# A change to a kernel

A Trainium2 kernel in raw Bass. Each change is traced through the code before it is run; then its result is given, and at the end why.

## The inputs

The reference program's inputs, by name, type and shape:

~~~text
x: float32 [12500, 128]
src: int32 [400000]
dst: int32 [400000]
edge_type_201: int32 [400000]
edge_type_8: int32 [400000]
L0_gnn_w1: float32 [8, 128, 128]
L0_gnn_sl1: float32 [128, 128]
L0_gnn_b1: float32 [128]
L0_gnn_w2: float32 [8, 128, 128]
L0_gnn_sl2: float32 [128, 128]
L0_gnn_b2: float32 [128]
L1_gnn_weight: float32 [128, 128]
L1_gnn_alpha: float32 [201, 1]
L1_gnn_bias: float32 [128]
~~~

## The kernel

This version passes the check below. Parts that the changes do not touch are left out, as marked.

~~~python
from contextlib import ExitStack
import concourse.bass as bass
from concourse import mybir
P = 128
WIN = 256
BLOCK = 19
LOOKAHEAD = 2
RING = 4
EPS = 1e-5
REST = 3
FAR = 1 << 20
def split(n, most=8192):
    for unit in (16, 10, 5, 2, 1):
        for rows in range(unit, n + 1, unit):
            if n % rows == 0 and n // rows <= most:
                return rows, n // rows
def build(nc, x, src, dst, etype, rel, w1, sl1, b1, w2, sl2, b2, weight, alpha, bias, out):
    fp32, i32, i16 = mybir.dt.float32, mybir.dt.int32, mybir.dt.int16
    ALU = mybir.AluOpType
    ACT = mybir.ActivationFunctionType
    NODES, D = x.shape
    EDGES = src.shape[0]
    R = w1.shape[0]
    TYPES = alpha.shape[0]
    TILES = -(-NODES // P)
    TAIL = NODES - (TILES - 1) * P
    CHUNKS = EDGES // P
    WINS = -(-NODES // WIN)
    VISITS = -(-(CHUNKS + WINS - 1) // BLOCK) * BLOCK
    BLOCKS = VISITS // BLOCK
    VT = -(-VISITS // P)
    HALF = (EDGES - NODES) // 2
    COLS = TILES * P
    assert TILES % 2 == 0 and TILES >= 4 and D == P and EDGES % P == 0 and VT >= 3 and WINS * WIN >= NODES
    GROUPS = [(g, min(5, BLOCK - g)) for g in range(0, BLOCK, 5)]
    NG = len(GROUPS)
    STEP_AT = [BLOCK // 3, BLOCK // 3 + 1, BLOCK // 3 + 2, BLOCK // 3 + 3, BLOCK - 2, BLOCK - 1]
    STEPS = len(STEP_AT)
    LATE = GROUPS[-1][0]
    FOLLOW = [BLOCK // 5, BLOCK // 2]
    LR = max(r for r in range(1, P + 1) if CHUNKS % r == 0)
    LC = CHUNKS // LR
    TAB = R * D
    HT = TAB // 2
    xt1 = nc.dram_tensor("xt1", (COLS * R, D), fp32, kind="Internal").ap()
    xt2 = nc.dram_tensor("xt2", ((COLS + P) * R, D), fp32, kind="Internal").ap()
    h2_d = nc.dram_tensor("h2_d", (COLS + P, D), fp32, kind="Internal").ap()
    row_d = nc.dram_tensor("row_d", (EDGES,), i32, kind="Internal").ap()
    tet_d = nc.dram_tensor("tet_d", (EDGES,), i32, kind="Internal").ap()
    last_d = nc.dram_tensor("last_d", (CHUNKS,), i32, kind="Internal").ap()
    base_d = nc.dram_tensor("base_d", (VT * P,), i32, kind="Internal").ap()
    with ExitStack() as ctx:
        def sb(name, shape, dt=fp32):
            return ctx.enter_context(nc.sbuf_tensor(name, shape, dt))
        def sem(name):
            return ctx.enter_context(nc.semaphore(name))
        x_res = sb("x_res", [P, TILES + 1, D])
        agg = sb("agg", [P, COLS + P])
        tables = sb("tables", [P, 4, VT * P])
        place_t, index_t, type_t, rtype_t = (tables[:, a, :] for a in range(4))
        base_t = sb("base_t", [1, VT * P], i32)
# ... lines 62 to 77 left out
        last_sb = sb("last_sb", [P, LC], i32)
# ... lines 79 to 87 left out
        base_r = sb("base_r", [P, P], i32)
# ... lines 89 to 94 left out
        stats = sb("stats", [P, TILES, 6])
        mean = sb("mean", [P, TILES])
        gap = sb("gap", [P, TILES])
        var = sb("var", [P, TILES])
        std = sb("std", [P, TILES])
        rstd = sb("rstd", [P, TILES])
        nmr = sb("nmr", [P, TILES])
# ... lines 102 to 127 left out
        bank = [ctx.enter_context(nc.psum_tensor(f"bank{i}", [P, 512], fp32)) for i in range(8)]
        last_b = index_t[0:WINS, 0:CHUNKS].bitcast(i32)
        last_f = place_t[0:WINS, 0:CHUNKS]
        below_o = type_t[0:WINS, 0:CHUNKS]
        here = agg[:, 0:CHUNKS].bitcast(i32)
        after = agg[:, CHUNKS:2 * CHUNKS].bitcast(i32)
        descends = agg[:, 0:CHUNKS]
        source_e = agg[:, 2 * CHUNKS:3 * CHUNKS].bitcast(i32)
        rel_e = rtype_t[:, 0:CHUNKS].bitcast(i32)
        reached = type_t[:, 0:VT * (WINS - 1)].rearrange("p (t w) -> p t w", w=WINS - 1)
        assert WINS <= P and 3 * CHUNKS <= COLS and EDGES == P * CHUNKS
        s_end = sem("end_of_destinations_set")
        s_pairs = sem("destination_pairs_loaded")
        s_x = sem("x_loaded")
        s_dst = sem("last_loaded")
        s_last = sem("last_stored")
        s_lastb = sem("last_broadcast")
        s_tet = sem("reverse_types_stored")
        s_w = sem("weights_loaded")
        s_w2 = sem("second_weights_loaded")
# ... lines 148 to 154 left out
        s_diag = sem("window_starts_on_diagonal")
# ... lines 156 to 158 left out
        s_baser = sem("base_rows_written")
        s_based = sem("bases_stored")
        s_base = sem("bases_loaded")
        s_edges = sem("sources_and_relations_loaded")
        s_row = sem("edge_rows_computed")
        s_rowd = sem("edge_rows_stored")
# ... lines 165 to 170 left out
        s_bn = sem("tile_stats_done")
        s_var = sem("variances_ready")
        s_std = sem("std_ready")
        s_norm = sem("norm_factors_ready")
# ... lines 175 to 216 left out
        block = ctx.enter_context(nc.Block())
        def need(eng, s, value):
            if not isinstance(value, int) or value > 0:
                eng.wait_ge(s, value)
        def over_tiles(eng, step):
            step(0, 0)
            step(1, 1)
            with eng.Fori(1, TILES // 2) as i:
                step(i * 2, 0)
                step(i * 2 + 1, 1)
        def lagged(eng, tiles, ahead, behind):
            ahead(0, 0)
            ahead(1, 1)
            behind(0, 0)
            ahead(2, 0)
            behind(1, 1)
            turns = (tiles - 3) // 2
            if turns:
                with eng.Fori(1, turns + 1) as i:
                    ahead(i * 2 + 1, 1)
                    behind(i * 2, 0)
                    ahead(i * 2 + 2, 0)
                    behind(i * 2 + 1, 1)
            for t in range(2 * turns + 2, tiles):
                if t + 1 < tiles:
                    ahead(t + 1, (t + 1) % 2)
                behind(t, t % 2)
        def over_windows(eng, step):
            step(0, 0)
            step(1, 1)
            if WINS >= 4:
                with eng.Fori(1, WINS // 2) as i:
                    step(i * 2, 0)
                    step(i * 2 + 1, 1)
            if WINS % 2:
                step(WINS - 1, 0)
        def follow_rest(eng, many, step, finish=lambda count: None):
            def turns(count):
                with eng.Fori(BLOCKS, BLOCKS + count) as j:
                    step(j)
                finish(count)
            with eng.If(many < 1):
                turns(REST)
            with eng.Else():
                turns(TILES)
        def over_blocks(eng, layer, step):
            step(0, layer * BLOCKS)
            with eng.Fori(1, BLOCKS) as j:
                step(j, j + layer * BLOCKS)
        def cols(t, width=P):
            return bass.ds(t * width, width)
        def half16(t, s):
            return t * 8 + (-8 * s)
        def stored(eng, t, s):
            eng.wait_ge(s_xts[s], half16(t, s))
        @block.sync
        def _(sp):
            cuts = [(TILES - 1) * q // 4 for q in range(5)]
            for a, b in zip(cuts, cuts[1:]):
                sp.dma_start(x_res[:, a:b, :], x[a * P:b * P, :].rearrange("(t p) d -> p t d", p=P)).then_inc(s_x, 16)
            sp.wait_ge(s_zero, 1)
            sp.dma_start(x_res[0:TAIL, TILES - 1, :], x[(TILES - 1) * P:NODES, :]).then_inc(s_x, 16)
            sp.wait_ge(s_dst, 16)
            sp.dma_start(last_d.rearrange("(a b) -> a b", a=LR), last_sb[0:LR, 0:LC]).then_inc(s_last, 16)
            sp.wait_ge(s_last, 16)
            sp.dma_start(last_b, last_d.partition_broadcast(WINS)).then_inc(s_lastb, 16)
            sp.dma_start(w_sb[:, :, :], w1.rearrange("r d e -> d r e")).then_inc(s_w, 16)
            sp.dma_start(sl_sb[:, :], sl1).then_inc(s_w, 16)
            sp.dma_start(weight_sb[:, :], weight).then_inc(s_w, 16)
            with nc.allow_non_contiguous_dma("biases as columns"):
                sp.dma_start(b_col[:, :], b1.rearrange("(d o) -> d o", o=1)).then_inc(s_w, 16)
                sp.dma_start(bias_sb[:, :], bias.partition_broadcast(P)).then_inc(s_w, 16)
                sp.dma_start(alpha_sb[:, :], alpha.rearrange("r o -> (r o)").partition_broadcast(P)).then_inc(s_w, 16)
            sp.wait_ge(s_row, 1)
            sp.dma_start(row_d.rearrange("(p c) -> p c", p=P), source_e).then_inc(s_rowd, 16)
            sp.wait_ge(s_baser, 1)
            sp.dma_start(base_d.rearrange("(t p) -> t p", p=P), base_r[0:VT, :]).then_inc(s_based, 16)
            sp.wait_ge(s_based, 16)
            sp.dma_start(base_t[:, :], base_d.rearrange("(o n) -> o n", o=1)).then_inc(s_base, 16)
            def store_rows(layer, table):
                def step(t, s):
                    done = t + (layer * TILES + 1)
                    need(sp, s_eva, done)
                    need(sp, s_evd, done)
                    rows = table.rearrange("(n r) d -> n (r d)", r=R)
                    sp.dma_start(rows[cols(t), :], xts[:, s, :]).then_inc(s_xts[s], 16)
                over_tiles(sp, step)
# ... lines 304 to 311 left out
            def store_follow(j):
                tile = sp.value_load(tile_r[0:1, bass.ds(j, 1)], min_val=0, max_val=TILES)
                first = sp.snap(tile * P)
                sp.wait_ge(f_out, j * 2 + 2)
                rows = xt2.rearrange("(n r) d -> n (r d)", r=R)
                sp.dma_start(rows[bass.ds(first, P), :], xts[:, 0, :]).then_inc(f_stored, 16)
            with sp.Fori(0, BLOCKS) as j:
                store_follow(j)
# ... lines 320 to 322 left out
            def store_normed(j):
                tile = sp.value_load(tile_r[0:1, bass.ds(j, 1)], min_val=0, max_val=TILES)
                first = sp.snap(tile * P)
                sp.wait_ge(e_h, j + 1)
                sp.dma_start(h2_d[bass.ds(first, P), :], hn[:, 0, :]).then_inc(e_stored, 16)
            with sp.Fori(0, BLOCKS) as j:
                store_normed(j)
            follow_rest(sp, sp.value_load(many_i[0:1, 0:1], min_val=0, max_val=1), store_normed,
                        lambda count: sp.wait_ge(e_stored, 16 * (BLOCKS + count)))
            sp.sem_inc(s_rows3, 1)
            sp.wait_ge(s_final, 1)
            for a, b in zip(cuts, cuts[1:]):
                sp.dma_start(out[a * P:b * P, :].rearrange("(t p) d -> p t d", p=P), x_res[:, a:b, :]).then_inc(s_out, 16)
            sp.dma_start(out[(TILES - 1) * P:NODES, :], x_res[0:TAIL, TILES - 1, :]).then_inc(s_out, 16)
            sp.wait_ge(s_out, 80)
        @block.gpsimd
        def _(pool):
            nc.gpsimd.iota(iota_i[:, :], pattern=[[1, max(WIN, TYPES)]], base=0, channel_multiplier=0).then_inc(s_iota, 1)
            nc.gpsimd.iota(row_i[:, :], pattern=[[0, 1]], base=0, channel_multiplier=1).then_inc(s_iota, 1)
            nc.gpsimd.iota(visit_i[:, :], pattern=[[P, VT]], base=0, channel_multiplier=1).then_inc(s_iota, 1)
            arrays = [a.rearrange("(c p) -> c p", p=P) for a in (dst, row_d, etype, tet_d)]
            pool.wait_ge(s_tet, 48)
            pool.wait_ge(s_rowd, 16)
            pool.wait_ge(s_chunks, 1)
            for t in range(VT):
                for a in range(4):
                    pool.indirect_dma_start(out=tables[:, a, t * P:(t + 1) * P].bitcast(i32), out_offset=None, in_=arrays[a],
                                            in_offset=bass.IndirectOffsetOnAxis(ap=chunk_i[:, t:t + 1], axis=0)
                                            ).then_inc(s_raw, 16)
            def gather_layer(layer, table):
                def step(j, n):
                    for g, (first, size) in enumerate(GROUPS):
                        pool.wait_ge(s_idx, n * NG + (g + 1))
                        need(pool, s_mm, n * BLOCK + (first + size - BLOCK))
                        pool.nop(nofuse=True)
                        for k in range(first, first + size):
                            pool.indirect_dma_start(out=msgs[:, k, :], out_offset=None, in_=table,
                                                    in_offset=bass.IndirectOffsetOnAxis(ap=index_s[:, k:k + 1], axis=0)
                                                    ).then_inc(s_g[g], 16)
                over_blocks(pool, layer, step)
            for s in range(2):
                pool.wait_ge(s_xts[s], 8 * TILES)
            gather_layer(0, xt1)
            pool.wait_ge(s_rows2, 1)
            gather_layer(1, xt2)
            pool.wait_ge(s_rows3, 1)
            gather_layer(2, h2_d)
        @block.scalar
        def _(act):
            with nc.allow_non_contiguous_dma("last destination of each chunk: one column"):
                act.dma_start(last_sb[0:LR, 0:LC],
                             dst.rearrange("(a b p) -> a b p", a=LR, p=P)[:, :, P - 1]).then_inc(s_dst, 16)
            act.dma_start(source_e, src.rearrange("(p c) -> p c", p=P)).then_inc(s_edges, 16)
            act.dma_start(rel_e, rel.rearrange("(p c) -> p c", p=P)).then_inc(s_edges, 16)
            act.dma_start(here, dst.rearrange("(p c) -> p c", p=P)).then_inc(s_pairs, 16)
            act.wait_ge(s_end, 1)
            act.dma_start(after[0:P - 1, :], dst[1:1 + (P - 1) * CHUNKS].rearrange("(p c) -> p c", c=CHUNKS)).then_inc(s_pairs, 16)
            act.dma_start(after[P - 1:P, 0:CHUNKS - 1],
                         dst[1 + (P - 1) * CHUNKS:EDGES].rearrange("(o c) -> o c", o=1)).then_inc(s_pairs, 16)
            for to, frm, n in ((0, HALF, HALF), (HALF, 0, HALF), (2 * HALF, 2 * HALF, NODES)):
                a, _b = split(n)
                act.dma_start(tet_d[to:to + n].rearrange("(a b) -> a b", a=a),
                             etype[frm:frm + n].rearrange("(a b) -> a b", a=a)).then_inc(s_tet, 16)
            act.wait_ge(s_var, 1)
            act.wait_ge(s_const, 1)
            nc.scalar.activation(std[:, :], var[:, :], ACT.Sqrt, bias=eps_c[:, 0:1]).then_inc(s_std, 1)
            act.wait_ge(s_norm, 1)
            def norm_tile(t, s):
                need(act, s_hT, t + (-1))
                nc.scalar.activation(hn[:, s, :], x_res[:, bass.ds(t, 1), :].rearrange("p o d -> p (o d)"), ACT.Relu,
                                     bias=nmr[:, bass.ds(t, 1)], scale=rstd[:, bass.ds(t, 1)]).then_inc(s_hn, 1)
            def evac():
                def step(t, s):
                    act.wait_ge(s_xf, t + 1)
                    if not isinstance(t, int) or t >= 2:
                        stored(act, t, s)
                    nc.scalar.copy(xts[:, s, 0:HT], bank[2 * s][:, 0:HT]).then_inc(s_eva, 1)
                return step
# ... lines 401 to 414 left out
            def convert_rest(t, s):
                need(act, s_tabT, t + (-1))
                nc.scalar.copy(conv[:, s, 1:4, :], tables[:, 1:4, cols(t)].bitcast(i32)).then_inc(s_conva, 1)
            def left_tables(t, s):
                act.wait_ge(s_tabT, t + 1)
                act.wait_ge(s_convd, t + 1)
                nc.scalar.copy(tables[:, 0:2, cols(t)],
                               bank[s][:, 0:2 * P].rearrange("p (a e) -> p a e", a=2)).then_inc(s_taba, 1)
            lagged(act, VT, convert_rest, left_tables)
            def follow_in(j):
                tile = act.value_load(tile_r[0:1, bass.ds(j, 1)], min_val=0, max_val=TILES)
                need(act, f_mm, j * 2)
                nc.scalar.activation(hq[:, :], agg[:, bass.ds(tile * P, P)], ACT.Relu).then_inc(f_in, 1)
            def follow_out(j, half):
                if half == 0:
                    need(act, f_stored, j * 16)
                act.wait_ge(f_mm, j * 2 + (half + 1))
                nc.scalar.copy(xts[:, 0, half * HT:(half + 1) * HT], bank[4 + half][:, 0:HT]).then_inc(f_out, 1)
            def residual_in(j):
                tile = act.value_load(tile_r[0:1, bass.ds(j, 1)], min_val=0, max_val=TILES)
                need(act, e_T, j)
                nc.scalar.activation(hq[:, :], agg[:, bass.ds(tile * P, P)], ACT.Relu).then_inc(e_in, 1)
            def residual_std(j):
                act.wait_ge(e_step, j * STEPS + 4)
                nc.scalar.activation(std_q[:, :], mv_q[:, 1:2], ACT.Sqrt, bias=eps_c[:, 0:1]).then_inc(e_std, 1)
            def residual_norm(j):
                need(act, e_stored, j * 16)
                act.wait_ge(e_step, j * STEPS + STEPS)
                nc.scalar.activation(hn[:, 0, :], sum_q[:, :], ACT.Relu, bias=nmr_q[:, 0:1],
                                     scale=rstd_q[:, 0:1]).then_inc(e_h, 1)
            def final_in(j):
                tile = act.value_load(tile_r[0:1, bass.ds(j, 1)], min_val=0, max_val=TILES)
                need(act, o_mm, j)
                nc.scalar.copy(hq[:, :], agg[:, bass.ds(tile * P, P)]).then_inc(o_in, 1)
            def indices(layer, types=None):
                def keep(j, n, late):
                    a, b = (LATE, BLOCK) if late else (0, LATE)
                    act.wait_ge(s_look, n * BLOCK + b)
                    nc.scalar.copy(types[:, bass.ds(j * BLOCK + a, b - a)], alpha_s[:, a:b]).then_inc(s_alpha[late], 1)
                def step(j, n):
                    for g, (first, size) in enumerate(GROUPS):
                        slots = slice(first, first + size)
                        columns = bass.ds(j * BLOCK + first, size)
                        need(act, s_g[g], n * (16 * size))
                        nc.scalar.copy(index_s[:, slots], (index_t if layer < 2 else index_t.bitcast(i32))[:, columns]
                                       ).then_inc(s_idx, 1)
                        need(act, s_add, n * BLOCK + (first + size - BLOCK))
                        nc.scalar.copy(place_s[:, slots], place_t[:, columns])
                        nc.scalar.copy(type_s[:, slots], (type_t if types is None else types)[:, columns]).then_inc(s_place, 1)
                        if layer == 0 and g >= NG - 2 and not (isinstance(j, int) and j == 0):
                            follow_out(j + (-1), g - (NG - 2))
                        if g >= NG - 2 and types is not None and not (isinstance(j, int) and j == 0):
                            keep(j + (-1), n + (-1), g - (NG - 2))
                        if layer == 1 and g >= NG - 2 and not (isinstance(j, int) and j == 0):
                            (residual_std if g == NG - 2 else residual_norm)(j + (-1))
                    if layer == 0:
                        follow_in(j)
                    if layer == 1:
                        residual_in(j)
                    if layer == 2:
                        final_in(j)
# ... lines 476 to 487 left out
            def rest(j):
                follow_in(j)
                follow_out(j, 0)
                follow_out(j, 1)
            follow_rest(act, act.value_load(many_i[0:1, 0:1], min_val=0, max_val=1), rest)
            def relu_window(w, s):
                nc.scalar.activation(agg[:, cols(w, WIN)], agg[:, cols(w, WIN)], ACT.Relu).then_inc(s_win, 1)
            over_windows(act, relu_window)
            indices(1, rtype_t)
            act.wait_ge(s_add, 2 * VISITS)
            residual_norm(BLOCKS - 1)
            def rest(j):
                residual_in(j)
                residual_std(j)
                residual_norm(j)
# ... lines 503 to 508 left out
        def _(dve):
            count = [0]
            def chain(ins):
                count[0] += 1
                ins.then_inc(s_dve, 1)
                dve.wait_ge(s_dve, count[0])
            nc.vector.memset(x_res[:, TILES - 1:TILES + 1, :], 0.0).then_inc(s_zero, 1)
            nc.vector.memset(after[:, CHUNKS - 1:CHUNKS], FAR).then_inc(s_end, 1)
            nc.vector.memset(ones[:, :], 1.0)
            dve.wait_ge(s_iota, 3)
            nc.vector.tensor_copy(iota_f[:, :], iota_i[:, :])
            nc.vector.tensor_copy(visit_f[:, :], visit_i[:, :])
            chain(nc.vector.tensor_copy(row_f[:, :], row_i[:, :]))
            nc.vector.tensor_scalar(win_first[:, :], row_f[:, :], float(WIN), None, ALU.mult)
            chain(nc.vector.tensor_scalar(ident[:, :], iota_f[:, 0:P], row_f[:, 0:1], None, ALU.is_equal))
            nc.vector.memset(eps_c[:, :], EPS).then_inc(s_const, 1)
            dve.wait_ge(s_x, 80)
            def tile_stats(t):
                nc.vector.bn_stats(stats[:, bass.ds(t, 1), :].rearrange("p o d -> p (o d)"),
                                   x_res[:, bass.ds(t, 1), :].rearrange("p o d -> p (o d)")).then_inc(s_bn, 1)
            def norm_factors(turn):
                dve.wait_ge(s_bn, turn * TILES)
                nc.vector.tensor_tensor(mean[:, :], stats[:, :, 1], stats[:, :, 4], ALU.add)
                nc.vector.tensor_tensor(gap[:, :], stats[:, :, 1], stats[:, :, 4], ALU.subtract)
                chain(nc.vector.tensor_tensor(var[:, :], stats[:, :, 2], stats[:, :, 5], ALU.add))
                nc.vector.tensor_scalar(mean[:, :], mean[:, :], 0.5, None, ALU.mult)
                chain(nc.vector.tensor_tensor(gap[:, :], gap[:, :], gap[:, :], ALU.mult))
                chain(nc.vector.tensor_scalar(gap[:, :], gap[:, :], 0.25, None, ALU.mult))
                nc.vector.scalar_tensor_tensor(var[:, :], var[:, :], 1.0 / D, gap[:, :], ALU.mult, ALU.add).then_inc(s_var, 1)
                dve.wait_ge(s_std, turn)
                chain(nc.vector.reciprocal(rstd[:, :], std[:, :]))
                nc.vector.scalar_tensor_tensor(nmr[:, :], mean[:, :], -1.0, rstd[:, :], ALU.mult, ALU.mult).then_inc(s_norm, 1)
            unroll = max(u for u in range(1, 9) if TILES % u == 0)
            with dve.Fori(0, TILES // unroll) as i:
                for u in range(unroll):
                    tile_stats(i * unroll + u)
            norm_factors(1)
            dve.wait_ge(s_edges, 32)
            nc.vector.scalar_tensor_tensor(source_e, source_e, float(R), rel_e, ALU.mult, ALU.add).then_inc(s_row, 1)
            dve.wait_ge(s_pairs, 48)
            chain(nc.vector.tensor_tensor(descends, after, here, ALU.is_lt))
            nc.vector.reduce_sum(descent_c[:, :], descends, mybir.AxisListType.X).then_inc(s_desc, 1)
            dve.wait_ge(s_desum, 1)
            chain(nc.vector.tensor_scalar(unsorted[:, :], bank[5][:, 0:1], 1.0, None, ALU.min))
            chain(nc.vector.tensor_scalar(unsorted_far[:, :], unsorted[:, :], float(FAR), None, ALU.mult))
            nc.vector.tensor_scalar(step_v[:, :], unsorted_far[:, :], float(WIN), None, ALU.add)
            nc.vector.tensor_copy(unsorted_i[:, :], unsorted[:, :]).then_inc(s_flag, 1)
            dve.wait_ge(s_lastb, 16)
            chain(nc.vector.tensor_copy(last_f, last_b))
            chain(nc.vector.tensor_scalar(below_o, last_f, win_first[0:WINS, 0:1], None, ALU.is_lt, ALU.add,
# ... lines 559 to 561 left out
            nc.vector.tensor_scalar(start_d[0:WINS, :], ident[0:WINS, 0:WINS], start_v[0:WINS, 0:1], None,
                                    ALU.mult).then_inc(s_diag, 1)
            dve.wait_ge(s_spread, 1)
            chain(nc.vector.tensor_copy(start_b[:, :], bank[7][:, 0:WINS]))
# ... lines 566 to 571 left out
            chain(nc.vector.tensor_tensor(first_v[:, :], visit_f[:, :], chunk_v[:, :], ALU.subtract))
            chain(nc.vector.tensor_scalar(first_v[:, :], first_v[:, :], step_v[:, 0:1], None, ALU.mult))
            nc.vector.tensor_copy(chunk_i[:, :], chunk_v[:, :]).then_inc(s_chunks, 1)
            nc.vector.tensor_scalar(base_v[:, :], first_v[:, :], float(WIN * (WINS - 1)), None, ALU.min).then_inc(s_chunks, 1)
            dve.wait_ge(s_baseT, 1)
            nc.vector.tensor_copy(base_r[0:VT, :], bank[6][0:VT, 0:P]).then_inc(s_baser, 1)
            def stationary(t, s):
                dve.wait_ge(s_hT, t + 1)
                need(dve, s_xf, t + (-1))
                nc.vector.tensor_copy(hs[:, s, :], bank[4 + s][:, 0:P]).then_inc(s_hs, 1)
            def evac():
                def step(t, s):
                    dve.wait_ge(s_xf, t + 1)
                    if not isinstance(t, int) or t >= 2:
                        stored(dve, t, s)
                    nc.vector.tensor_copy(xts[:, s, HT:TAB], bank[2 * s + 1][:, 0:HT]).then_inc(s_evd, 1)
                    nc.vector.tensor_scalar(agg[:, cols(t)], bank[6 + s][:, 0:P], b_col[:, 0:1], None,
                                            ALU.add).then_inc(s_ag, 1)
                return step
            dve.wait_ge(s_w, 96)
            dve.wait_ge(s_rowd, 16)
            lagged(dve, TILES, stationary, evac())
            dve.wait_ge(s_raw, VT * 64)
            def convert_places(t, s):
                need(dve, s_tabT, t + (-1))
                nc.vector.tensor_scalar(conv[:, s, 0, :], place_t[:, cols(t)].bitcast(i32), first_v[:, bass.ds(t, 1)], None,
                                        ALU.subtract).then_inc(s_convd, 1)
            def right_tables(t, s):
                dve.wait_ge(s_tabT, t + 1)
                nc.vector.tensor_copy(tables[:, 2:4, cols(t)],
                                      bank[2 + s][:, 0:2 * P].rearrange("p (a e) -> p a e", a=2)).then_inc(s_tabd, 1)
            lagged(dve, VT, convert_places, right_tables)
            nc.vector.memset(alpha_sb[:, 0:1], 0.0)
            nc.vector.memset(agg[:, COLS:COLS + P], 0.0).then_inc(s_const, 1)
            dve.wait_ge(s_const, 2)
            dve.wait_ge(s_base, 16)
            dve.wait_ge(s_taba, VT)
            chain(nc.vector.tensor_scalar(sorted_1[:, :], unsorted[0:1, :], -1.0, 1.0, ALU.mult, ALU.add))
# ... lines 610 to 645 left out
            def final_step(j):
                tile = dve.value_load(tile_r[0:1, bass.ds(j, 1)], min_val=0, max_val=TILES)
                row = x_res[:, bass.ds(tile, 1), :].rearrange("p o d -> p (o d)")
                dve.wait_ge(o_mm, j + 1)
                nc.vector.tensor_tensor(row, row, bank[4][:, 0:P], ALU.add).then_inc(o_add, 1)
            def aggregate(layer, lookup):
                def step(j, n):
                    bases = []
                    def build_onehot(k):
                        if k in [first for first, _ in GROUPS]:
                            g = [first for first, _ in GROUPS].index(k)
                            dve.wait_ge(s_place, n * NG + (g + 1))
                        if layer < 2:
                            ins = nc.vector.tensor_scalar(onehot[:, k % RING, :], iota_f[:, 0:WIN], place_s[:, k:k + 1], None,
                                                          ALU.is_equal)
                        else:
                            ins = nc.vector.tensor_scalar(onehot[:, k % RING, :], iota_f[:, 0:WIN], place_s[:, k:k + 1],
                                                          type_s[:, k:k + 1], ALU.is_equal, ALU.mult)
                        ins.then_inc(s_oh, 1)
                    for k in range(LOOKAHEAD):
                        build_onehot(k)
                    for k in range(BLOCK):
                        if lookup and k in (0, LATE):
                            need(dve, s_alpha[k == LATE], n)
                        for first, size in GROUPS:
                            if k == first:
                                _, values = nc.values_load_multi_w_load_instructions(
                                    base_t[0:1, bass.ds(j * BLOCK + first, size)], engines=[dve.engine],
                                    min_val=0, max_val=WIN * (WINS - 1),
                                    skip_runtime_bounds_check_because="written with a minimum against the last window's first column")
                                bases.extend(values)
                        if k + LOOKAHEAD < BLOCK:
                            build_onehot(k + LOOKAHEAD)
                        need(dve, s_add, n * BLOCK + k)
                        if lookup:
                            nc.vector.scalar_tensor_tensor(look_o[:, k % RING, :], iota_f[:, 0:TYPES], type_s[:, k:k + 1],
                                                           alpha_sb[:, :], ALU.is_equal, ALU.mult,
                                                           accum_out=alpha_s[:, k:k + 1]).then_inc(s_look, 1)
                        if layer == 1 and k in STEP_AT:
                            residual_step(j, STEP_AT.index(k), False)
                        if layer == 2 and k == STEP_AT[0]:
                            final_step(j)
                        dve.wait_ge(s_mm, n * BLOCK + (k + 1))
                        window = agg[:, bass.ds(bases[k], WIN)]
                        nc.vector.tensor_tensor(window, window, bank[k % RING][:, 0:WIN], ALU.add).then_inc(s_add, 1)
                def general(j, n):
                    dve.wait_ge(g_open, n + 1)
                    for k in range(BLOCK):
# ... lines 694 to 703 left out
                        with dve.Fori(0, WINS) as w:
# ... lines 705 to 708 left out
                            else:
                                nc.vector.tensor_scalar(onehot[:, 0, :], iota_f[:, 0:WIN], place_g[:, 0:1],
                                                        type_s[:, k:k + 1], ALU.is_equal, ALU.mult).then_inc(g_oh, 1)
                            dve.wait_ge(g_mm, w + (k * WINS + 1))
                            nc.vector.tensor_scalar(place_g[:, :], place_g[:, :], float(WIN), None,
                                                    ALU.subtract).then_inc(g_place, 1)
                            nc.vector.tensor_tensor(agg[:, cols(w, WIN)], agg[:, cols(w, WIN)], bank[0][:, 0:WIN], ALU.add)
                        dve.drain().then_inc(s_add, 1)
# ... lines 717 to 727 left out
            def self_term(w, s):
                dve.wait_ge(s_wm, w + 1)
                nc.vector.tensor_scalar(agg[:, cols(w, WIN)], bank[6 + s][:, 0:WIN], b_col[:, 0:1], None,
                                        ALU.add).then_inc(s_wa, 1)
            over_windows(dve, self_term)
            dve.wait_ge(s_wa, WINS)
# ... lines 734 to 738 left out
            for kept in s_alpha:
                dve.wait_ge(kept, 2 * BLOCKS)
            nc.vector.tensor_tensor(type_t, type_t, rtype_t, ALU.add).then_inc(s_wgt, 1)
            def rest(j):
                for step in range(STEPS):
                    residual_step(j, step, True)
# ... lines 745 to 760 left out
            def transpose_tile(t, s):
                pe.wait_ge(s_hn, t + 1)
                need(pe, s_hs, t + (-1))
                nc.tensor.transpose(bank[4 + s][:, 0:P], hn[:, s, :], ident[:, :]).then_inc(s_hT, 1)
            def transform():
                def step(t, s):
                    pe.wait_ge(s_hs, t + 1)
                    need(pe, s_eva, t + (-1))
                    need(pe, s_ag, t + (-1))
                    for half in range(2):
                        nc.tensor.matmul(bank[2 * s + half][:, 0:HT], hs[:, s, :],
                                         w_sb[:, half * R // 2:(half + 1) * R // 2, :].rearrange("p r d -> p (r d)"),
                                         start=True, stop=True)
                    nc.tensor.matmul(bank[6 + s][:, 0:P], sl_sb[:, :], hs[:, s, :], start=True, stop=True).then_inc(s_xf, 1)
                return step
            pe.wait_ge(s_w, 96)
            lagged(pe, TILES, transpose_tile, transform())
            def table_tile(t, s):
                pe.wait_ge(s_conva, t + 1)
                pe.wait_ge(s_convd, t + 1)
                need(pe, s_taba, t + (-1))
                need(pe, s_tabd, t + (-1))
                for a in range(4):
                    last = nc.tensor.transpose(bank[s + a // 2 * 2][:, a % 2 * P:(a % 2 + 1) * P], conv[:, s, a, :], ident[:, :])
                last.then_inc(s_tabT, 1)
# ... lines 786 to 797 left out
            def follow(j, half):
                pe.wait_ge(f_in, j + 1)
                need(pe, f_out, j * 2 + (half - 1))
                nc.tensor.matmul(bank[4 + half][:, 0:HT], hq[:, :],
                                 w_sb[:, half * R // 2:(half + 1) * R // 2, :].rearrange("p r d -> p (r d)"),
                                 start=True, stop=True).then_inc(f_mm, 1)
            def residual_tile(j):
                pe.wait_ge(e_in, j + 1)
                need(pe, e_step, j * STEPS + (1 - STEPS))
                nc.tensor.transpose(bank[4][:, 0:P], hq[:, :], ident[:, :]).then_inc(e_T, 1)
            def final_product(j):
                pe.wait_ge(o_in, j + 1)
                need(pe, o_add, j)
                nc.tensor.matmul(bank[4][:, 0:P], hq[:, :], weight_sb[:, :], start=True, stop=True).then_inc(o_mm, 1)
            def products(layer):
                def step(j, n):
                    for g, (first, size) in enumerate(GROUPS):
                        pe.wait_ge(s_g[g], n * (16 * size) + 16 * size)
                        for k in range(first, first + size):
                            need(pe, s_add, n * BLOCK + (k - LOOKAHEAD))
                            pe.wait_ge(s_oh, n * BLOCK + (k + 1))
                            nc.tensor.matmul(bank[k % RING][:, 0:WIN], msgs[:, k, :], onehot[:, k % RING, :],
                                             start=True, stop=True).then_inc(s_mm, 1)
                            if layer == 0 and k in FOLLOW:
                                follow(j, FOLLOW.index(k))
                            if layer == 1 and k == FOLLOW[0]:
                                residual_tile(j)
                            if layer == 2 and k == FOLLOW[0]:
                                final_product(j)
# ... lines 827 to 857 left out
            def rest(j):
                follow(j, 0)
                follow(j, 1)
            pe.wait_ge(s_order, 1)
            follow_rest(pe, pe.value_load(many_i[0:1, 0:1], min_val=0, max_val=1), rest)
            def self_window(w, s):
                pe.wait_ge(s_win, w + 1)
                need(pe, s_wa, w + (-1))
                nc.tensor.matmul(bank[6 + s][:, 0:WIN], sl_sb[:, :], agg[:, cols(w, WIN)],
                                 start=True, stop=True).then_inc(s_wm, 1)
# ... lines 868 to 872 left out
_INS = ["x", "src", "dst", "edge_type_201", "edge_type_8", "L0_gnn_w1", "L0_gnn_sl1", "L0_gnn_b1", "L0_gnn_w2",
        "L0_gnn_sl2", "L0_gnn_b2", "L1_gnn_weight", "L1_gnn_alpha", "L1_gnn_bias"]
def kernel(**inputs):
# ... lines 876 to 881 left out
    for name in _INS:
        a = _np.ascontiguousarray(inputs[name])
        arrays[f"in_{name}_dram"] = a
        args.append(nc.dram_tensor(f"in_{name}_dram", a.shape, _mybir.dt.from_np(a.dtype), kind="ExternalInput").ap())
    args.append(nc.dram_tensor("out_0_dram", inputs["x"].shape, _mybir.dt.float32, kind="ExternalOutput").ap())
# ... lines 887 to 890 left out
~~~

## The check

Each version is built for the chip and then run in the instruction-level simulator with its race detector on. The run must end, and the outputs must be finite and agree with the reference within bounds. A version can fail by a data race, a semaphore race, a deadlock, NaN or inf, wrong values, a read of memory that it has not written, or a refusal by the build. The simulator fills memory that was never written with NaN and refuses most reads of bytes that still belong to an earlier tile.

## Change 1, to the kernel above

~~~diff
--- before.py
+++ after.py
@@ -132,13 +132,14 @@
         here = agg[:, 0:CHUNKS].bitcast(i32)
         after = agg[:, CHUNKS:2 * CHUNKS].bitcast(i32)
         descends = agg[:, 0:CHUNKS]
-        source_e = agg[:, 2 * CHUNKS:3 * CHUNKS].bitcast(i32)
+        source_e = index_t[:, 0:CHUNKS].bitcast(i32)
         rel_e = rtype_t[:, 0:CHUNKS].bitcast(i32)
         reached = type_t[:, 0:VT * (WINS - 1)].rearrange("p (t w) -> p t w", w=WINS - 1)
-        assert WINS <= P and 3 * CHUNKS <= COLS and EDGES == P * CHUNKS
+        assert WINS <= P and 2 * CHUNKS <= COLS and EDGES == P * CHUNKS
         s_end = sem("end_of_destinations_set")
         s_pairs = sem("destination_pairs_loaded")
-        s_x = sem("x_loaded")
+        s_x = [sem(f"x_quarter_{q}_loaded") for q in range(4)]
+        s_xtail = sem("x_last_tile_loaded")
         s_dst = sem("last_loaded")
         s_last = sem("last_stored")
         s_lastb = sem("last_broadcast")
@@ -224,19 +225,23 @@
             with eng.Fori(1, TILES // 2) as i:
                 step(i * 2, 0)
                 step(i * 2 + 1, 1)
-        def lagged(eng, tiles, ahead, behind):
+        def lagged(eng, tiles, ahead, behind, aside=None):
             ahead(0, 0)
             ahead(1, 1)
             behind(0, 0)
             ahead(2, 0)
             behind(1, 1)
             turns = (tiles - 3) // 2
-            if turns:
-                with eng.Fori(1, turns + 1) as i:
-                    ahead(i * 2 + 1, 1)
-                    behind(i * 2, 0)
-                    ahead(i * 2 + 2, 0)
-                    behind(i * 2 + 1, 1)
+            pause = 1 + turns // 8 if aside else 1
+            for part, (a, b) in enumerate(((1, pause), (pause, turns + 1))):
+                if part and aside:
+                    aside()
+                if b > a:
+                    with eng.Fori(a, b) as i:
+                        ahead(i * 2 + 1, 1)
+                        behind(i * 2, 0)
+                        ahead(i * 2 + 2, 0)
+                        behind(i * 2 + 1, 1)
             for t in range(2 * turns + 2, tiles):
                 if t + 1 < tiles:
                     ahead(t + 1, (t + 1) % 2)
@@ -263,6 +268,7 @@
             step(0, layer * BLOCKS)
             with eng.Fori(1, BLOCKS) as j:
                 step(j, j + layer * BLOCKS)
+        quarters = [((TILES - 1) * q // 4, (TILES - 1) * (q + 1) // 4) for q in range(4)]
         def cols(t, width=P):
             return bass.ds(t * width, width)
         def half16(t, s):
@@ -271,15 +277,15 @@
             eng.wait_ge(s_xts[s], half16(t, s))
         @block.sync
         def _(sp):
-            cuts = [(TILES - 1) * q // 4 for q in range(5)]
-            for a, b in zip(cuts, cuts[1:]):
-                sp.dma_start(x_res[:, a:b, :], x[a * P:b * P, :].rearrange("(t p) d -> p t d", p=P)).then_inc(s_x, 16)
+            sp.dma_start(here, dst.rearrange("(p c) -> p c", p=P)).then_inc(s_pairs, 16)
+            sp.wait_ge(s_end, 1)
+            sp.dma_start(after[0:P - 1, :], dst[1:1 + (P - 1) * CHUNKS].rearrange("(p c) -> p c", c=CHUNKS)).then_inc(s_pairs, 16)
+            sp.dma_start(after[P - 1:P, 0:CHUNKS - 1],
+                         dst[1 + (P - 1) * CHUNKS:EDGES].rearrange("(o c) -> o c", o=1)).then_inc(s_pairs, 16)
             sp.wait_ge(s_zero, 1)
-            sp.dma_start(x_res[0:TAIL, TILES - 1, :], x[(TILES - 1) * P:NODES, :]).then_inc(s_x, 16)
-            sp.wait_ge(s_dst, 16)
-            sp.dma_start(last_d.rearrange("(a b) -> a b", a=LR), last_sb[0:LR, 0:LC]).then_inc(s_last, 16)
-            sp.wait_ge(s_last, 16)
-            sp.dma_start(last_b, last_d.partition_broadcast(WINS)).then_inc(s_lastb, 16)
+            sp.dma_start(x_res[0:TAIL, TILES - 1, :], x[(TILES - 1) * P:NODES, :]).then_inc(s_xtail, 16)
+            for q, (a, b) in enumerate(quarters):
+                sp.dma_start(x_res[:, a:b, :], x[a * P:b * P, :].rearrange("(t p) d -> p t d", p=P)).then_inc(s_x[q], 16)
             sp.dma_start(w_sb[:, :, :], w1.rearrange("r d e -> d r e")).then_inc(s_w, 16)
             sp.dma_start(sl_sb[:, :], sl1).then_inc(s_w, 16)
             sp.dma_start(weight_sb[:, :], weight).then_inc(s_w, 16)
@@ -287,6 +293,13 @@
                 sp.dma_start(b_col[:, :], b1.rearrange("(d o) -> d o", o=1)).then_inc(s_w, 16)
                 sp.dma_start(bias_sb[:, :], bias.partition_broadcast(P)).then_inc(s_w, 16)
                 sp.dma_start(alpha_sb[:, :], alpha.rearrange("r o -> (r o)").partition_broadcast(P)).then_inc(s_w, 16)
+            sp.wait_ge(s_diag, 1)
+            sp.dma_start(source_e, src.rearrange("(p c) -> p c", p=P)).then_inc(s_edges, 16)
+            sp.dma_start(rel_e, rel.rearrange("(p c) -> p c", p=P)).then_inc(s_edges, 16)
+            for to, frm, n in ((0, HALF, HALF), (HALF, 0, HALF), (2 * HALF, 2 * HALF, NODES)):
+                a, _b = split(n)
+                sp.dma_start(tet_d[to:to + n].rearrange("(a b) -> a b", a=a),
+                             etype[frm:frm + n].rearrange("(a b) -> a b", a=a)).then_inc(s_tet, 16)
             sp.wait_ge(s_row, 1)
             sp.dma_start(row_d.rearrange("(p c) -> p c", p=P), source_e).then_inc(s_rowd, 16)
             sp.wait_ge(s_baser, 1)
@@ -331,7 +344,7 @@
                         lambda count: sp.wait_ge(e_stored, 16 * (BLOCKS + count)))
             sp.sem_inc(s_rows3, 1)
             sp.wait_ge(s_final, 1)
-            for a, b in zip(cuts, cuts[1:]):
+            for a, b in quarters:
                 sp.dma_start(out[a * P:b * P, :].rearrange("(t p) d -> p t d", p=P), x_res[:, a:b, :]).then_inc(s_out, 16)
             sp.dma_start(out[(TILES - 1) * P:NODES, :], x_res[0:TAIL, TILES - 1, :]).then_inc(s_out, 16)
             sp.wait_ge(s_out, 80)
@@ -371,18 +384,11 @@
         def _(act):
             with nc.allow_non_contiguous_dma("last destination of each chunk: one column"):
                 act.dma_start(last_sb[0:LR, 0:LC],
-                             dst.rearrange("(a b p) -> a b p", a=LR, p=P)[:, :, P - 1]).then_inc(s_dst, 16)
-            act.dma_start(source_e, src.rearrange("(p c) -> p c", p=P)).then_inc(s_edges, 16)
-            act.dma_start(rel_e, rel.rearrange("(p c) -> p c", p=P)).then_inc(s_edges, 16)
-            act.dma_start(here, dst.rearrange("(p c) -> p c", p=P)).then_inc(s_pairs, 16)
-            act.wait_ge(s_end, 1)
-            act.dma_start(after[0:P - 1, :], dst[1:1 + (P - 1) * CHUNKS].rearrange("(p c) -> p c", c=CHUNKS)).then_inc(s_pairs, 16)
-            act.dma_start(after[P - 1:P, 0:CHUNKS - 1],
-                         dst[1 + (P - 1) * CHUNKS:EDGES].rearrange("(o c) -> o c", o=1)).then_inc(s_pairs, 16)
-            for to, frm, n in ((0, HALF, HALF), (HALF, 0, HALF), (2 * HALF, 2 * HALF, NODES)):
-                a, _b = split(n)
-                act.dma_start(tet_d[to:to + n].rearrange("(a b) -> a b", a=a),
-                             etype[frm:frm + n].rearrange("(a b) -> a b", a=a)).then_inc(s_tet, 16)
+                              dst.rearrange("(a b p) -> a b p", a=LR, p=P)[:, :, P - 1]).then_inc(s_dst, 16)
+            act.wait_ge(s_dst, 16)
+            act.dma_start(last_d.rearrange("(a b) -> a b", a=LR), last_sb[0:LR, 0:LC]).then_inc(s_last, 16)
+            act.wait_ge(s_last, 16)
+            act.dma_start(last_b, last_d.partition_broadcast(WINS)).then_inc(s_lastb, 16)
             act.wait_ge(s_var, 1)
             act.wait_ge(s_const, 1)
             nc.scalar.activation(std[:, :], var[:, :], ACT.Sqrt, bias=eps_c[:, 0:1]).then_inc(s_std, 1)
@@ -522,29 +528,6 @@
             nc.vector.tensor_scalar(win_first[:, :], row_f[:, :], float(WIN), None, ALU.mult)
             chain(nc.vector.tensor_scalar(ident[:, :], iota_f[:, 0:P], row_f[:, 0:1], None, ALU.is_equal))
             nc.vector.memset(eps_c[:, :], EPS).then_inc(s_const, 1)
-            dve.wait_ge(s_x, 80)
-            def tile_stats(t):
-                nc.vector.bn_stats(stats[:, bass.ds(t, 1), :].rearrange("p o d -> p (o d)"),
-                                   x_res[:, bass.ds(t, 1), :].rearrange("p o d -> p (o d)")).then_inc(s_bn, 1)
-            def norm_factors(turn):
-                dve.wait_ge(s_bn, turn * TILES)
-                nc.vector.tensor_tensor(mean[:, :], stats[:, :, 1], stats[:, :, 4], ALU.add)
-                nc.vector.tensor_tensor(gap[:, :], stats[:, :, 1], stats[:, :, 4], ALU.subtract)
-                chain(nc.vector.tensor_tensor(var[:, :], stats[:, :, 2], stats[:, :, 5], ALU.add))
-                nc.vector.tensor_scalar(mean[:, :], mean[:, :], 0.5, None, ALU.mult)
-                chain(nc.vector.tensor_tensor(gap[:, :], gap[:, :], gap[:, :], ALU.mult))
-                chain(nc.vector.tensor_scalar(gap[:, :], gap[:, :], 0.25, None, ALU.mult))
-                nc.vector.scalar_tensor_tensor(var[:, :], var[:, :], 1.0 / D, gap[:, :], ALU.mult, ALU.add).then_inc(s_var, 1)
-                dve.wait_ge(s_std, turn)
-                chain(nc.vector.reciprocal(rstd[:, :], std[:, :]))
-                nc.vector.scalar_tensor_tensor(nmr[:, :], mean[:, :], -1.0, rstd[:, :], ALU.mult, ALU.mult).then_inc(s_norm, 1)
-            unroll = max(u for u in range(1, 9) if TILES % u == 0)
-            with dve.Fori(0, TILES // unroll) as i:
-                for u in range(unroll):
-                    tile_stats(i * unroll + u)
-            norm_factors(1)
-            dve.wait_ge(s_edges, 32)
-            nc.vector.scalar_tensor_tensor(source_e, source_e, float(R), rel_e, ALU.mult, ALU.add).then_inc(s_row, 1)
             dve.wait_ge(s_pairs, 48)
             chain(nc.vector.tensor_tensor(descends, after, here, ALU.is_lt))
             nc.vector.reduce_sum(descent_c[:, :], descends, mybir.AxisListType.X).then_inc(s_desc, 1)
@@ -575,6 +558,33 @@
             nc.vector.tensor_scalar(base_v[:, :], first_v[:, :], float(WIN * (WINS - 1)), None, ALU.min).then_inc(s_chunks, 1)
             dve.wait_ge(s_baseT, 1)
             nc.vector.tensor_copy(base_r[0:VT, :], bank[6][0:VT, 0:P]).then_inc(s_baser, 1)
+            def tile_stats(t):
+                nc.vector.bn_stats(stats[:, bass.ds(t, 1), :].rearrange("p o d -> p (o d)"),
+                                   x_res[:, bass.ds(t, 1), :].rearrange("p o d -> p (o d)")).then_inc(s_bn, 1)
+            dve.wait_ge(s_xtail, 16)
+            tile_stats(TILES - 1)
+            for q, (a, b) in enumerate(quarters):
+                dve.wait_ge(s_x[q], 16)
+                unroll = min(8, b - a)
+                with dve.Fori(0, (b - a) // unroll) as i:
+                    for u in range(unroll):
+                        tile_stats(i * unroll + (a + u))
+                for t in range(a + (b - a) // unroll * unroll, b):
+                    tile_stats(t)
+            dve.wait_ge(s_bn, TILES)
+            nc.vector.tensor_tensor(mean[:, :], stats[:, :, 1], stats[:, :, 4], ALU.add)
+            nc.vector.tensor_tensor(gap[:, :], stats[:, :, 1], stats[:, :, 4], ALU.subtract)
+            chain(nc.vector.tensor_tensor(var[:, :], stats[:, :, 2], stats[:, :, 5], ALU.add))
+            nc.vector.tensor_scalar(mean[:, :], mean[:, :], 0.5, None, ALU.mult)
+            chain(nc.vector.tensor_tensor(gap[:, :], gap[:, :], gap[:, :], ALU.mult))
+            chain(nc.vector.tensor_scalar(gap[:, :], gap[:, :], 0.25, None, ALU.mult))
+            nc.vector.scalar_tensor_tensor(var[:, :], var[:, :], 1.0 / D, gap[:, :], ALU.mult, ALU.add).then_inc(s_var, 1)
+            dve.wait_ge(s_std, 1)
+            chain(nc.vector.reciprocal(rstd[:, :], std[:, :]))
+            nc.vector.scalar_tensor_tensor(nmr[:, :], mean[:, :], -1.0, rstd[:, :], ALU.mult, ALU.mult).then_inc(s_norm, 1)
+            def edge_rows():
+                dve.wait_ge(s_edges, 32)
+                nc.vector.scalar_tensor_tensor(source_e, source_e, float(R), rel_e, ALU.mult, ALU.add).then_inc(s_row, 1)
             def stationary(t, s):
                 dve.wait_ge(s_hT, t + 1)
                 need(dve, s_xf, t + (-1))
@@ -589,8 +599,7 @@
                                             ALU.add).then_inc(s_ag, 1)
                 return step
             dve.wait_ge(s_w, 96)
-            dve.wait_ge(s_rowd, 16)
-            lagged(dve, TILES, stationary, evac())
+            lagged(dve, TILES, stationary, evac(), aside=edge_rows)
             dve.wait_ge(s_raw, VT * 64)
             def convert_places(t, s):
                 need(dve, s_tabT, t + (-1))
~~~

### Trace

1. The hunks, in order.
 - `source_e` moves from `agg[:, 2*CHUNKS:3*CHUNKS]` to `index_t[:, 0:CHUNKS]`; the assert loosens to `2 * CHUNKS <= COLS`; `s_x` becomes four semaphores and `s_xtail` is new.
 - `lagged` gains `aside`, with its `Fori` cut at `pause`.
 - `quarters` replaces `cuts`.
 - Sync: the pair loads come first, then the x tail, x quarters and weights; then `wait_ge(s_diag, 1)`, the `source_e`/`rel_e` loads and the `tet_d` copies; the `last_d` and `last_b` transfers go away. The final `out` stores use `quarters`.
 - Scalar: keeps the `last_sb` load and takes the `last_d` store and the `last_b` load; loses edges, pairs and types.
 - Vector: the stats, norm factors and edge row formula leave the front; the stats go after `s_baser`, split by quarter; `edge_rows` becomes a function.
 - Vector: `wait_ge(s_rowd, 16)` is removed and `lagged` gets `aside=edge_rows`.

2. Does the new `source_e` collide with `last_b = index_t[0:WINS, 0:CHUNKS]`? The same bytes are used. `last_b` is written by the scalar queue's DMA and read by `chain(nc.vector.tensor_copy(last_f, last_b))`, which waits on `s_dve`. The later `start_d` op increments `s_diag`, and the sync queue holds the source load behind `sp.wait_ge(s_diag, 1)`. The copy has completed by then. `rel_e` lies in `rtype_t`, and none of the printed early aliases (`last_f` in `place_t`, `below_o` and `reached` in `type_t`) touch it. These bytes are clear.

3. Can the gather into `tables` overwrite `source_e` or `rel_e` early? Pool waits `s_rowd` at 16. The row store follows `s_row`, which the edge formula raises after reading both operands. Its full count means the store has read `source_e`. That closes it. The formula has two SBUF inputs starting at partition 0 and is legal on VectorE.

4. `wait_ge(s_rowd, 16)` went away in front of the tile loop. It guarded `agg`, where `source_e` used to live. What is still in `agg` there? `here`, `after` and `descends`. The comparison is chained, and `reduce_sum` raises `s_desc`; the vector engine then waits `s_desum`. The PE side of that pair is in lines left out, but the unchanged protocol takes `descent_c` from the finished reduction. So `agg` is free before `evac` writes it.

5. The pair loads: `here` is issued first, `after[0:P-1, :]` and the last row only after `wait_ge(s_end, 1)`, which follows the FAR memset. Three DMAs give 48, matching `dve.wait_ge(s_pairs, 48)`. The loads are on sync ahead of any wait that needs them. Closed.

6. Stats: one call for TILES-1 behind `s_xtail`, then each quarter [a, b) behind its own semaphore, with a looped part of `(b - a) // unroll * unroll` and a remainder. The total is 1 + (TILES-1) = TILES, which meets `wait_ge(s_bn, TILES)`. The tail load waits `s_zero`, after the memset of columns TILES-1 and TILES. Scalar's Sqrt waits `s_var` and `s_const`, both raised by the vector engine without needing scalar output. Closed.

7. Does moving the statistics later break PE's order? Transposes to banks 4 and 5 need `s_hn`, which needs `s_norm`, now raised after the reads of `bank[5]`, `bank[7]` and `bank[6]`. Transform into bank 6 needs `s_hs`, raised after the `base_r` copy on the same vector queue. The orders hold.

8. Now the split loop. `pause = 1 + turns // 8`, where `turns = (TILES - 3) // 2`. Take TILES = 40: turns = 18, pause = 3. The vector engine runs ahead(0), ahead(1), behind(0), ahead(2), behind(1), then `Fori(1, 3)`, and only afterwards `aside()`. What does the first trip, i = 1, need? It calls `ahead(3, 1)` and `behind(2, 0)`. `ahead(3, 1)` waits `s_hT` at 4 and `s_xf` at 2; PE's transform of tiles 0 and 1 needs no store.

9. `behind(2, 0)` is the `evac` step. With t a loop register, `if not isinstance(t, int) or t >= 2: stored(dve, t, s)` applies, so it waits `s_xts[0]` for `half16(2, 0)` = 16. That is the completion of the store of tile 0 from `xts[:, 0, :]`.

10. Who raises `s_xts[0]`? `sp.dma_start(rows[cols(t), :], xts[:, s, :]).then_inc(s_xts[s], 16)` inside `store_rows`, driven by `over_tiles(sp, step)`. It is defined, hence called, on sync after these lines: `sp.wait_ge(s_row, 1)`, the `row_d` store, `sp.wait_ge(s_baser, 1)`, the base store and load. The call itself is in lines left out, but it cannot precede the definition, and the step issues on `sp`. Sync executes its queue in program order, so no tile store issues until `s_row` reaches 1.

11. Who raises `s_row`? Only the op in `edge_rows`, which is now `aside`. It sits after the first part of the loop. So the vector engine waits in `behind(2, 0)` for a store that sync issues only after `s_row`, and `s_row` comes only after that same loop. Scalar's `evac` at tile 2 also waits `stored`, so it cannot help. The cycle has no timing escape.

12. Is the first part ever empty? It is for turns below 8, i.e. TILES below 19 (with even TILES, at most 18). Then `Fori(1, 1)` is skipped by `if b > a`, `aside` runs right after `behind(1, 1)`, tiles 0 and 1 need no store, and sync proceeds. Does the printed code fix TILES? `TILES >= 4` and `VT >= 3` do not. The fraction `turns // 8`, the x quarters unrolled up to eight and the many-window machinery fit a graph of dozens of tiles, where at least one trip runs ahead of the pause. In the version before the change, `s_row` was raised well before the tile loop, so this wait was always satisfiable.

13. Other `lagged` users pass no `aside`: pause = 1, part 0 is empty and part 1 is `Fori(1, turns + 1)`, identical to before. PE and scalar run unsplit loops over the same tiles, so their counts agree.

14. Weighing: buffer moves and semaphore counts close, with no race found on the moved bytes. The single fault is the cycle between the vector engine's wait on `s_xts[0]` and sync's wait on `s_row`; it is met on every schedule if TILES is 19 or more. The forecast is a hang in the first tile loop, with the remaining doubt resting on the node count.

Verdict before the run: it deadlocks (chance of passing: 13 in 100).

### Result

The version deadlocked.

~~~text
DeadlockException: Deadlock detected!
simulate(): machine quiescent with 7 timeline(s) still parked — deadlock:
  Core 0: SP waits for DVE, DVE waits for SP.
  The program has branches, so an instruction said to be still to come may never run.
  Core 0: SP is stuck at I-75 (DMACopy, kernel.py:304): edge_rows_computed (Sem128) is 0 and must be >= 1. DVE I-2835 (TensorScalarPtr, kernel.py:587) would add 1, but comes 12 instructions after I-2805, where DVE is stuck.
  Core 0: DVE is stuck at I-2805 (TensorCopy, kernel.py:597): tile_rows_stored_0 (Sem147) is 0 and must be >= 16. SP I-82 (DMACopy, kernel.py:315) would add 16, but comes 4 instructions after I-75, where SP is stuck; 1 more instruction would add to it.
  Core 0: ACT is stuck at I-1199 (TensorCopy, kernel.py:405): tile_rows_stored_0 (Sem147) is 0 and must be >= 16. SP I-82 (DMACopy, kernel.py:315) would add 16, but comes 4 instructions after I-75, where SP is stuck; 1 more instruction would add to it.
  Core 0: PL is stuck at I-355 (EventSemaphore, just before kernel.py:362): edge_rows_stored (Sem129) is 0 and must be >= 16. SP I-75 (DMACopy, kernel.py:304) would add 16, but SP is stuck at it.
  Core 0: PE is stuck at I-7893 (EventSemaphore, just before kernel.py:773): normed_tile_ready (Sem140) is 5 and must be >= 6. ACT I-1194 (Activation, kernel.py:398) adds 1 on each pass of its loop, and ACT is stuck in that loop at I-1199; 1 more instruction would add to it.
~~~

## Trying a fix

Steps 8 to 11 found this: SP I-75 waits for Sem128, DVE I-2805 for Sem147 at 16. Moving the row_d store to the pool queue, its only reader, frees the tile stores and keeps edge_rows inside the loop; forcing pause to 1 would give that up.

~~~diff
--- before.py
+++ after.py
@@ -301,6 +301,4 @@
                 sp.dma_start(tet_d[to:to + n].rearrange("(a b) -> a b", a=a),
                              etype[frm:frm + n].rearrange("(a b) -> a b", a=a)).then_inc(s_tet, 16)
-            sp.wait_ge(s_row, 1)
-            sp.dma_start(row_d.rearrange("(p c) -> p c", p=P), source_e).then_inc(s_rowd, 16)
             sp.wait_ge(s_baser, 1)
             sp.dma_start(base_d.rearrange("(t p) -> t p", p=P), base_r[0:VT, :]).then_inc(s_based, 16)
@@ -355,4 +353,6 @@
             nc.gpsimd.iota(visit_i[:, :], pattern=[[P, VT]], base=0, channel_multiplier=1).then_inc(s_iota, 1)
             arrays = [a.rearrange("(c p) -> c p", p=P) for a in (dst, row_d, etype, tet_d)]
+            pool.wait_ge(s_row, 1)
+            pool.dma_start(row_d.rearrange("(p c) -> p c", p=P), source_e).then_inc(s_rowd, 16)
             pool.wait_ge(s_tet, 48)
             pool.wait_ge(s_rowd, 16)
~~~

Sync now needs only s_baser and s_based before the tile stores, and both precede the vector tile loop. The edge loads are issued earlier too, so edge_rows can finish and pool can store row_d; its s_rowd wait still precedes every gather. The semaphore count stays 16. The risk is a left-out line that relied on sync having seen s_row, or a fault that the deadlock hid; both look small. Chance of passing: 86 in 100.

The patched version passed the check.

The run confirms that the cycle is gone and that no second fault showed; the patched version was not run on a chip. The patch cures the fault and keeps `edge_rows` at its place, giving up no printed overlap. "Sync now needs only s_baser and s_based" is false: it also waits for `s_end`, `s_zero`, `s_diag` and, per tile, `s_eva` and `s_evd`. That "both precede the vector tile loop" holds for `s_baser` alone: nothing orders the completion that raises `s_based` before that loop, but it needs nothing from the loop either. That pool is the only reader of `row_d` holds for the printed lines. Setting `pause` to 1 is another place to mend (not run).

## Why change 1 failed

The deciding rule comes from the code and the message: a wait on an engine's queue holds back every later DMA issued there. Before the change the formula stood in front of the tile loop, so sync's wait for it was met before any tile needed a store. A chip would hang too (not run): the waits are real semaphore waits, and the debugging page of the Trainium skill lists unsatisfiable waits as a cause of hangs.

The trace in hindsight. The forecast was right, by the real cause, which steps 9 to 11 name. Step 12's and 14's bound holds: `turns` reaches 8 at TILES = 19, and an even TILES must be at least 20. The result settles that doubt: DVE stuck before I-2835 means the first part was not empty. Step 10 rested on the left-out call of `store_rows`; the message confirms it, with I-82 after I-75. Step 4 rested on left-out PE lines and step 8 on an assumed TILES of 40.

Step 6 passes over one dependence when it says that `s_var` needs no scalar output: DVE now reaches `s_var` only after `dve.wait_ge(s_lastb, 16)`, and the `last_b` load behind it is issued from scalar's queue. Scalar issues that load before it waits for `s_var`, so no cycle follows and the step's conclusion stands.

The deadlocked run could not test the checks in steps 2 to 7 beyond the hang. The patched version ran to its end with the race detector on, with the buffer moves in place, and no race was reported.

To carry over. When a producer is moved later on its queue, for instance into the middle of a software-pipelined loop, list every wait that it now stands behind, and check whether whatever satisfies one of them first waits, directly or through another queue, for that producer.
